# A change to a kernel

A Trainium2 kernel in raw Bass. Each change is traced through the code before it is run; then its result is given, and at the end why.

## The inputs

From the reference program:

~~~python
kernel_name = 'mk_seq_preln_d2_jaxref_r8_461a20'
~~~

The reference program's inputs, by name, type and shape:

~~~text
L0_attn_resid_pre: float32 [2, 1024, 256]
L0_attn_Wq: float32 [2048, 256]
L0_attn_Wk: float32 [2048, 256]
L0_attn_Wv: float32 [2048, 256]
L0_attn_Wo: float32 [256, 2048]
L0_ffn_w_gate_up: float32 [2048, 256]
L0_ffn_w_proj: float32 [256, 1024]
L1_attn_in_proj_weight: float32 [1024, 256]
L1_attn_conv1d_weight: float32 [512, 4]
L1_attn_x_proj_weight: float32 [160, 512]
L1_attn_dt_proj_weight: float32 [512, 128]
L1_attn_dt_proj_bias: float32 [512]
L1_attn_A_log: float32 [512, 16]
L1_attn_D: float32 [512]
L1_attn_out_proj_weight: float32 [256, 512]
L1_ffn_w_gate: float32 [256, 1024]
L1_ffn_w_up: float32 [256, 1024]
L1_ffn_w_down: float32 [1024, 256]
~~~

## The kernel

This version passes the check below. Parts that the changes do not touch are left out, as marked.

~~~python
import math
from contextlib import ExitStack
import numpy as np
import concourse.bass as bass
from concourse import mybir
F32 = mybir.dt.float32
F32R = mybir.dt.float32r
BF16 = mybir.dt.bfloat16
ACT = mybir.ActivationFunctionType
ALU = mybir.AluOpType
AX_X = mybir.AxisListType.X
P = 128
BANK = 512
B, S, D = 2, 1024, 256
KD = D // P
TILES = S // P
H, DH = 16, 128
# ... lines 18 to 25 left out
QUAD = 4
UNITS = 2 * B * TILES // QUAD
# ... lines 28 to 30 left out
LN_EPS = 1e-5
# ... lines 32 to 34 left out
def program(nc, x_in, slopes_in, wqk_in, wv_in, wo_in, wgu0_in, wp0_in, win_in, wx_in, wdt_in,
            wout_in, vec_in, alog_in, wgu1_in, wdn1_in, out):
    ctx = ExitStack()
    with ctx:
        def sem(name):
            return ctx.enter_context(nc.semaphore(name))
        def dram(name, shape, dt):
            return nc.dram_tensor(name, shape, dt).ap()
        def place(stack, name, shape, dt=F32):
            return stack.enter_context(nc.sbuf_tensor(name, shape, dt))
        x = place(ctx, "x", [P, B * TILES, D])
        ident = place(ctx, "ident", [P, P])
        ident_bf = place(ctx, "ident_bf", [P, P], BF16)
        half_neg = place(ctx, "half_neg", [P, TILES])
# ... lines 49 to 58 left out
        ps = ctx.enter_context(nc.psum_tensor("ps", [P, 8, BANK], F32))
# ... lines 60 to 65 left out
        PLACES = 3
# ... lines 67 to 138 left out
        dn_hi = place(mem, "dn_hi", [P, KF, D], F32R)
        dn_lo = place(mem, "dn_lo", [P, KF, D], F32R)
        f_mem = ExitStack()
        f_xn = place(f_mem, "f_xn", [P, 2, D])
        f_xh = place(f_mem, "f_xh", [P, 2, D], F32R)
        f_xl = place(f_mem, "f_xl", [P, 2, D], F32R)
        f_sg = place(f_mem, "f_sg", [P, 2, BANK])
        f_h = place(f_mem, "f_h", [P, 2, F])
        f_hh = place(f_mem, "f_hh", [P, 2, F], F32R)
        f_hl = place(f_mem, "f_hl", [P, 2, F], F32R)
# ... lines 149 to 154 stand in the diff
        g_xl = place(mem, "g_xl", [P, 2, KD, BANK], F32R)
        g_sg = place(mem, "g_sg", [P, 2, BANK])
        g_h = place(mem, "g_h", [P, 2, 4, BANK])
# ... lines 158 to 164 left out
        m_u = place(uy_mem, "m_u", [P, DT, S])
        m_y = place(uy_mem, "m_y", [P, DT, S])
# ... lines 167 to 180 left out
        m_xh0 = place(pre, "m_xh0", [P, KD, S], F32R)
        m_xl0 = place(pre, "m_xl0", [P, KD, S], F32R)
# ... lines 183 to 196 left out
        m_e = m_uT[:, :, :, :].rearrange("p h t c -> p (h t c)").rearrange("p (e n) -> p e n", n=S)
        m_xn1 = m_uT[:, 0, :, :]
# ... lines 199 to 205 stand in the diff
        q_in, q_cast, q_step, q_absd, q_tp, q_ev_act, q_ev_dve, a_exp = (sem(n) for n in (
            "q_in", "q_cast", "q_step", "q_abs", "q_transposed", "q_evacuated_act", "q_evacuated_dve", "a_exp"))
        pool_const = sem("pool_const")
        n_stat, n_mv, n_eps, n_rstd, n_xn, n_tp, n_hi, n_lo = (sem(n) for n in (
            "n_stat", "n_mv", "n_eps", "n_rstd", "n_xn", "n_transposed", "n_hi", "n_lo"))
# ... lines 211 to 242 left out
        def phase_end(eng, me, number):
            eng.drain().then_inc(ends[me], 1)
            for other in ends:
                if other != me:
                    eng.wait_ge(ends[other], number)
# ... lines 248 to 250 left out
            return 2 * (n % 2)
        def unit(b, half, it, v, e):
# ... lines 253 to 259 stand in the diff
        EXP_ROWS = (0, 1, 2, 3, 4, 5, 6, 7, 12, 13, 8, 9, 10, 11, 14, 15)
        USES = ("s12", "v1", "out1", "s13", "s10", "s8", "s11", "s9", "qk0", "s14", "qk1", "s15",
# ... lines 262 to 264 left out
        def has(name, begin, last):
            if begin and name == "out1":
                return False
            return not last or name == "out0" or (name[0] != "q" and USES.index(name) < HALF)
        def s_count(p, name, last=False):
            mine = [n for n in USES[:USES.index(name) + 1] if n[0] in "qs" and has(n, False, last)]
            return p * 20 + (FIRST_S + len(mine))
        def copy_count(p, name, last=False):
# ... lines 273 to 277 left out
        def _(sp):
# ... lines 279 to 324 left out
            with sp.Fori(0, PAIRS - 2) as q:
# ... lines 326 to 332 left out
            phase_end(sp, "sp", PH_A)
            at = 0
            for src, cols in ((win_in, KD * 2 * DI), (wx_in, DT * (DR + 2 * DN)), (wdt_in, DI), (wout_in, DT * D)):
# ... lines 336 to 342 stand in the diff
                sp.wait_ge(m_bc_out, 16 * (b + 1))
                sp.wait_ge(m_sp, 5 * DT * (b + 1))
                for half in range(2):
                    with sp.Fori(0, DN // RING) as it:
# ... lines 347 to 355 left out
            rows = wdn1_in.rearrange("(q e) (h c d) -> c q e h d", e=4, c=4, d=D)
            for c in range(4):
                sp.dma_start(raw[c * 32:(c + 1) * 32, NGU:NQ].rearrange("q (e h d) -> q e h d", e=4, d=D),
                             rows[c]).then_inc(fw_in, 16)
# ... lines 360 to 365 left out
        def pe_norm(pe, n, xn, bank0=0):
            for half in range(2):
                for k in range(KD):
                    for t in range(4):
                        if k == 0:
                            pe.wait_ge(n_xn, TILES * n + 4 * half + t + 1)
                        mm = nc.tensor.transpose(ps[:, bank0 + 2 * half + k, t * P:(t + 1) * P],
                                                 xn[:, 4 * half + t, k * P:(k + 1) * P], ident[:, :])
                    mm.then_inc(n_tp, 1)
        def pe_free(pe, p, pos, begin=False, last=False):
# ... lines 376 to 392 left out
        def pe_qk(pe, p, b, m, pos):
            pe.wait_ge(w_lo_s, p + 1)
            u, kind = m // 2, m % 2
            for c in range(2):
                bank = ps[:, s_bank(pos) + c, :]
# ... lines 398 to 403 left out
        def pe_v(pe, p, b, m, pos):
            pe.wait_ge(wv_lo_s, p + 1)
            for t in range(4):
                tok = (4 * m + t) * P
                cols = ps[:, s_bank(pos) + t // 2, (t % 2) * 2 * DH:(t % 2 + 1) * 2 * DH]
# ... lines 409 to 449 left out
        def pe_product(pe, p, idx):
# ... lines 451 to 457 left out
            for i, (a, w) in enumerate(((0, 0), (0, 1), (1, 0))):
                if a:
                    pe.wait_ge(pt_read, p * 24 + (idx + 1 + 2))
                cols = (edge_hi, edge_lo)[a][:, :] if r0 == 3 else (pt_hi, pt_lo)[a][:, idx % PLACES, c0:BANK]
# ... lines 462 to 464 left out
        def pe_out(pe, p, m, pos):
            pe.wait_ge(wo_lo_s, p + 1)
            pe.wait_ge(z_read, p * 4 + (3 + m + 2))
            for t in range(4):
                tok = (4 * m + t) * P
                cols = ps[:, s_bank(pos) + t // 2, (t % 2) * D:(t % 2 + 1) * D]
# ... lines 471 to 475 left out
        def pe_attention(pe):
# ... lines 477 to 490 left out
            def body(p, b, nb, begin=False):
                last = nb is None
                for pos, name in enumerate(USES):
                    if pos % 2 == 0:
                        pe_transposes(pe, p, pos)
                        pe_transposes(pe, p, pos + 1)
                    if has(name, begin, last):
                        pe_free(pe, p, pos, begin, last)
                        use(p, b, nb, pos)
                    if pos:
                        pe_product(pe, p, pos - 1)
                    elif not begin:
                        pe_product(pe, p - 1, 2 * HALF - 1)
# ... lines 504 to 522 left out
            pe.wait_ge(n_lo, 8)
# ... lines 524 to 533 left out
        def pe_quant(pe):
            for n in range(12):
                if n >= 4:
                    pe.wait_ge((q_ev_act, q_ev_dve)[n % 2], (n - 4) // 2 + 1)
                bank = ps[:, n % 4, :].bitcast(BF16)
                for i in range(4):
                    if n < 8:
                        k, r = n // 4, 4 * (n % 4)
                        off = (r + i) * D + k * P
                    else:
                        blk = 2 * (n - 8) + i // 2
# ... lines 545 to 550 stand in the diff
                    pe.wait_ge(f_xn_s, p * 2 + (j + 1))
                    for k in range(KD):
                        mm = nc.tensor.transpose(ps[:, 4, j * D + k * P:j * D + (k + 1) * P],
                                                 f_xn[:, j, k * P:(k + 1) * P], ident[:, :])
                    mm.then_inc(f_xt, 1)
            def gate_up(p, j):
                pe.wait_ge(f_xt_lo, p + 1)
                for c in range(2):
                    s = 2 * j + c
                    pe.wait_ge(f_hd, p * 4 + (s + 1))
                    for half in range(2):
                        seq = [(a, w, k) for a, w in passes(True) for k in range(KD)]
                        for i, (a, w, k) in enumerate(seq):
                            mm = nc.tensor.matmul(ps[:, 2 * (s % 2) + half, :],
                                                  (f_xh, f_xl)[a][:, j, k * P:(k + 1) * P],
                                                  gu_hi[:, k, half * F + c * BANK:half * F + (c + 1) * BANK],
                                                  start=(i == 0), stop=(i == len(seq) - 1))
                    mm.then_inc(f_gu, 1)
            def hidden_t(p, j):
                for q in range(2):
                    pe.wait_ge(f_ht_lo, p * 4 + (2 * j + q + 1))
                    pe.wait_ge(f_hd, p * 4 + (2 * j + q + 1 + 2))
                    for i in range(4):
                        blk = 4 * q + i
                        mm = nc.tensor.transpose(ps[:, 5 + q, i * P:(i + 1) * P],
                                                 f_h[:, j, blk * P:(blk + 1) * P], ident[:, :])
                    mm.then_inc(f_ht, 1)
            def down(p, j):
                pe.wait_ge(f_ht_lo, p * 4 + (2 * j + 2 + 2))
                pe.wait_ge(f_res, p * 2 + (j + 2))
                seq = [(a, w, k) for a, w in passes(True) for k in range(KF)]
                for i, (a, w, k) in enumerate(seq):
                    mm = nc.tensor.matmul(ps[:, 7, j * D:(j + 1) * D], (f_hh, f_hl)[a][:, j, k * P:(k + 1) * P],
                                          dn_hi[:, k, :], start=(i == 0), stop=(i == len(seq) - 1))
                mm.then_inc(f_dn, 1)
            def body(p, begin=False, end=False):
                gate_up(p, 0)
                if not begin:
                    hidden_t(p - 1, 1)
                    down(p - 1, 0)
                gate_up(p, 1)
                if not end:
                    xt(p + 1)
                hidden_t(p, 0)
                if not begin:
                    down(p - 1, 1)
            xt(0)
            pe.wait_ge(q_ev_act, 6)
            pe.wait_ge(q_ev_dve, 6)
            body(0, begin=True)
# ... lines 601 to 607 stand in the diff
        def parts_of(u):
            if u < UNITS - 1:
                return ((0, BANK, 4 * u),)
# ... lines 611 to 622 left out
        def pe_sparse(pe):
            def gate_up(u, e, part=0):
# ... lines 625 to 639 left out
            def down(u, t):
# ... lines 641 to 665 left out
            for part in range(2):
                for e in range(4):
                    gate_up(UNITS - 1, e, part)
                    if e % 2:
                        down(UNITS - 3, 2 * part + e // 2)
            for u in (UNITS - 2, UNITS - 1):
                for t in range(QUAD):
                    down(u, t)
        def pe_in_proj(pe, b, e, c, bank):
            hi, lo = m_x[b]
            seq = [(a, w, k) for a, w in passes() for k in range(KD)]
            for i, (a, w, k) in enumerate(seq):
                mm = nc.tensor.matmul(ps[:, bank, :], (win_hi, win_lo)[w][:, k, e * P:(e + 1) * P],
# ... lines 679 to 689 stand in the diff
                for part, (lo_c, hi_c) in enumerate(((0, DR), (DR, DR + 2 * DN))):
                    for c in range(2):
# ... lines 692 to 696 left out
                                                  stop=(k == DT - 1 and (a, w) == (1, 0)))
                        if k == DT - 1:
# ... lines 699 to 704 stand in the diff
                pe_norm(pe, B + 1, m_xn1, 4)
            for k in range(1, DT):
                x_proj(k)
            pe.wait_ge(m_in_read, 16 * (b + 1))
            pe.wait_ge(n_lo, 4 * (B + 2))
# ... lines 710 to 786 left out
        def pe_mamba_out(pe, b, ks, tiles=range(TILES)):
            for k in ks:
                pe.wait_ge(y_lo, DT * b + k + 1)
            for t in tiles:
                seq = [(a, w, k) for k in ks for a, w in passes()]
                for i, (a, w, k) in enumerate(seq):
                    mm = nc.tensor.matmul(ps[:, 4 * b + t // 2, (t % 2) * D:(t % 2 + 1) * D],
# ... lines 794 to 799 left out
        def _(pe):
            pe.wait_ge(pool_const, 4)
            pe_attention(pe)
# ... lines 803 to 812 stand in the diff
            pe_in_x(pe, 1, range(4))
            pe.wait_ge(y_skip, DT)
            pe_mamba_out(pe, 0, (0, 1))
            pe_in_x(pe, 1, range(4, 8))
# ... lines 817 to 825 left out
        def act_norm(act, n, hi, bank0=0):
            for half in range(2):
                for k in range(KD):
                    act.wait_ge(n_tp, 4 * n + 2 * half + k + 1)
                    nc.scalar.activation(hi[:, k, half * BANK:(half + 1) * BANK], ps[:, bank0 + 2 * half + k, :],
                                         ACT.Copy).then_inc(n_hi, 1)
        def act_attention(act):
            flat4, flat3 = "p a b c -> p (a b c)", "p a b -> p (a b)"
            def split_qk(p):
                act.wait_ge(w_in, p * 16 + 16)
                nc.scalar.activation(wqk_hi[:, :, :, :].rearrange(flat4), wqk_raw[:, :, :, :].rearrange(flat4),
                                     ACT.Copy).then_inc(w_hi_s, 1)
            def split_v(p):
                act.wait_ge(wv_in_s, p * 16 + 16)
                nc.scalar.activation(wv_hi[:, :, :].rearrange(flat3), wv_raw[:, :, :].rearrange(flat3),
                                     ACT.Copy).then_inc(w_hi_s, 1)
            def split_out(p):
                act.wait_ge(wo_in_s, p * 16 + 16)
                act.wait_ge(o_full, p * 2)
                nc.scalar.activation(wo_hi[:, :, :].rearrange(flat3), wo_raw[:, :, :].rearrange(flat3),
                                     ACT.Copy).then_inc(wo_hi_s, 1)
# ... lines 847 to 883 left out
            def body(p, b, begin=False, two_on=True, last=False):
# ... lines 885 to 981 left out
            nc.scalar.activation(v_hi[:, 0:4, :].rearrange("p t n -> p (t n)"),
                                 ps[:, 2:4, :].rearrange("p a n -> p (a n)"), ACT.Copy).then_inc(v_split, 1)
# ... lines 984 to 1007 left out
            return parts
        def act_ffn_weights(act, chunks):
# ... lines 1010 to 1015 stand in the diff
                nc.scalar.activation(f_xh[:, :, :].rearrange("p j d -> p (j d)"), ps[:, 4, :],
                                     ACT.Copy).then_inc(f_xt_hi, 1)
            def silu(p, s):
                act.wait_ge(f_gu, p * 4 + (s + 1))
                nc.scalar.activation(f_sg[:, s % 2, :], ps[:, 2 * (s % 2), :], ACT.Silu).then_inc(f_silu, 1)
            def after(p, j):
                act.wait_ge(f_hd, p * 4 + (2 * j + 2 + 2))
                if j == 1:
                    act.wait_ge(f_ss, p * 2 + 1)
                act.wait_ge(f_ssp, p * 2 + (j + 1))
                nc.scalar.activation(f_sq[:, j, :], f_h[:, j, :], ACT.Square,
                                     accum_out=f_ssq[:, j:j + 1]).then_inc(f_ss, 1)
            def ht_hi(p, j):
                for q in range(2):
                    act.wait_ge(f_ht, p * 4 + (2 * j + q + 1))
                    nc.scalar.activation(f_hh[:, j, q * BANK:(q + 1) * BANK], ps[:, 5 + q, :],
                                         ACT.Copy).then_inc(f_ht_hi, 1)
            def body(p, begin=False, end=False):
                silu(p, 0)
                silu(p, 1)
                if not begin:
                    ht_hi(p - 1, 1)
                after(p, 0)
                silu(p, 2)
                silu(p, 3)
                if not end:
                    xt_hi(p + 1)
                ht_hi(p, 0)
                after(p, 1)
            xt_hi(0)
            body(0, begin=True)
# ... lines 1047 to 1054 stand in the diff
                nc.scalar.activation(g_xh[:, q % 2, k, :], turned_rows(q, k), ACT.Copy).then_inc(g_xh_s, 1)
        def act_sparse(act):
            def silu(u, e, part=0):
                lo, hi, first = parts_of(u)[part]
                n = first + e
                act.wait_ge(g_gu, n + 1)
                if n >= 2:
                    act.wait_ge(g_hd, n - 1)
                nc.scalar.activation(g_sg[:, n % 2, 0:hi - lo], ps[:, 2 * (n % 2), 0:hi - lo],
                                     ACT.Silu).then_inc(g_silu, 1)
# ... lines 1065 to 1070 left out
            def h_hi(u, c):
                toks = slice(c * BANK // 2, (c + 1) * BANK // 2)
                act.wait_ge(g_sp, 2 * u + c + 1)
                nc.scalar.activation(g_hh[:, u % 2, :, toks], g_h[:, u % 2, :, toks], ACT.Copy).then_inc(g_hh_s, 1)
# ... lines 1075 to 1089 left out
            final = UNITS - 1
# ... lines 1091 to 1101 left out
        def mamba_weights():
            flat3 = "p k n -> p (k n)"
            parts, at = [], 0
            for hi, lo, cols in ((win_hi, win_lo, KD * 2 * DI), (wx_hi, wx_lo, DT * (DR + 2 * DN)),
                                 (wdt_hi, wdt_lo, DI), (wout_hi, wout_lo, DT * D)):
                flat = (lambda t: t[:, :]) if hi is wdt_hi else (lambda t: t[:, :, :].rearrange(flat3))
                parts.append((raw[:, at:at + cols], flat(hi), flat(lo)))
                at += cols
            return parts
        def act_mamba_weights(act):
            act.wait_ge(mw_in, 64)
            for whole, hi, _ in mamba_weights():
                nc.scalar.activation(hi, whole, ACT.Copy).then_inc(mw_hi, 1)
        def act_in_x(act, b, e):
            if e == 0:
                act.wait_ge(m_pad, b + 1)
            if e >= 2:
# ... lines 1119 to 1125 stand in the diff
                                     scale=conv_w[:, e * DC + DC - 1:e * DC + DC]).then_inc(m_in_read, 1)
        def act_mamba_pre(act, b):
            for e in range(DT):
# ... lines 1129 to 1131 left out
                nc.scalar.activation(xc_hi[:, e, :], m_xc[:, e, :], ACT.Copy).then_inc(m_xc_hi, 1)
                if e < 2:
                    act_in_x(act, b, e + 2)
                if e == 2 and b == 0:
                    act_norm(act, B + 1, m_xh1, 4)
            act_table(act, ACT.Exp)
            for c in range(2):
                act.wait_ge(m_xd_full, 4 * b + c + 1)
                nc.scalar.activation(m_dl_h[:, c * BANK:(c + 1) * BANK], ps[:, 2 * c, :],
                                     ACT.Copy).then_inc(m_xd_read, 1)
            for c in range(2):
                act.wait_ge(m_xd_full, 4 * b + 2 + c + 1)
                nc.scalar.activation(m_bc[:, c * BANK:(c + 1) * BANK], ps[0:2 * DN, 2 * c + 1, :],
                                     ACT.Copy).then_inc(m_xd_read, 1)
# ... lines 1146 to 1211 left out
        def act_y_hi(act, b, tiles):
            for e in tiles:
                act.wait_ge(yz_done, DT * b + e + 1)
                nc.scalar.activation(m_yh[:, e, :], m_xc[:, e, :], ACT.Copy).then_inc(y_hi, 1)
# ... lines 1216 to 1218 left out
        def act_quant(act):
            for n in range(0, 12, 2):
                act.wait_ge(q_tp, n + 1)
                nc.scalar.activation(quant_bank(n), ps[:, n % 4, :].bitcast(BF16)[:, 0:BANK],
                                     ACT.Copy).then_inc(q_ev_act, 1)
        @block.scalar
        def _(act):
# ... lines 1226 to 1228 left out
            act_attention(act)
            phase_end(act, "act", PH_A)
# ... lines 1231 to 1238 stand in the diff
            act_mamba_scan(act, 0)
            act_in_x(act, 1, 0)
# ... lines 1241 to 1255 left out
        def dve_norm_stats(dve, n, b):
            for t in range(TILES):
                nc.vector.bn_stats(stats[:, t, :], x[:, b * TILES + t, :]).then_inc(n_stat, 1)
            for t in range(TILES):
                dve.wait_ge(n_stat, TILES * n + t + 1)
                nc.vector.bn_aggr(mv[:, t, :], stats[:, t, :]).then_inc(n_mv, 1)
        def dve_norm_xn(dve, n, b, xn):
            dve.wait_ge(n_rstd, n + 1)
            for t in range(TILES):
                nc.vector.tensor_scalar(xn[:, t, :], x[:, b * TILES + t, :], mv[:, t, 0:1], rstd[:, t:t + 1],
                                        ALU.subtract, ALU.mult).then_inc(n_xn, 1)
        def dve_norm_lo(dve, n, lo, hi, bank0=0):
            for half in range(2):
                for k in range(KD):
                    dve.wait_ge(n_hi, 4 * n + 2 * half + k + 1)
                    cols = slice(half * BANK, (half + 1) * BANK)
                    nc.vector.tensor_tensor(lo[:, k, cols], ps[:, bank0 + 2 * half + k, :],
                                            hi[:, k, cols].bitcast(F32), ALU.subtract).then_inc(n_lo, 1)
        def dve_attention(dve):
# ... lines 1275 to 1329 left out
            def z_rest(p, u, g):
                dve.wait_ge(z_split, p * 4 + (2 * u + g + 1))
                cols = slice(g * BANK, (g + 1) * BANK)
                nc.vector.tensor_tensor(z_lo[:, u, cols], ps[:, 6 + g, :], z_hi[:, u, cols].bitcast(F32),
                                        ALU.subtract).then_inc(z_read, 1)
            def residual(p, b, m, pos):
                dve.wait_ge(o_full, p * 2 + (m + 1))
                dve.wait_ge(o_added, p * 2 + m)
                rows = x[:, b * TILES + 4 * m:b * TILES + 4 * m + 4, :].rearrange("p t d -> p (t d)")
                nc.vector.tensor_tensor(rows, ps[:, s_bank(pos):s_bank(pos) + 2, :].rearrange("p a n -> p (a n)"), rows,
                                        ALU.add).then_inc(o_added, 1)
# ... lines 1341 to 1344 left out
            def q_parts(p, b):
                n = Q_COLS[b]
                step = [0]
# ... lines 1348 to 1353 left out
                def after():
                    dve.wait_ge(q_step, p * 10 + step[0])
# ... lines 1356 to 1385 left out
            def body(p, b, nb, begin=False, before=None, one_on=True):
# ... lines 1387 to 1518 left out
            with dve.Fori(1, PAIRS - 1) as it:
                body(it, 0, 0)
            body(PAIRS - 1, 0, 1)
            body(PAIRS, 1, 1, before=0)
            with dve.Fori(PAIRS + 1, LAST_PAIR) as it:
                body(it, 1, 1)
            body(LAST_PAIR, 1, None, one_on=False)
            z_rest(LAST_PAIR, 1, 1)
            residual(LAST_PAIR, 1, 1, 0)
        def dve_mamba_residual(dve, b):
            for i in range(TILES // 2):
# ... lines 1530 to 1535 stand in the diff
                    row = x[:, bass.ds(p * 2 + j, 1), :].rearrange("p o d -> p (o d)")
                    nc.vector.bn_stats(stats[:, j, :], row).then_inc(f_stat, 1)
                for j in range(2):
                    dve.wait_ge(f_stat, p * 2 + (j + 1))
                    dve.sem_inc(seen, 1)
                    nc.vector.bn_aggr(mv[:, j, :], stats[:, j, :]).then_inc(f_mv, 1)
            def norm(p):
                for j in range(2):
                    row = x[:, bass.ds(p * 2 + j, 1), :].rearrange("p o d -> p (o d)")
                    dve.wait_ge(f_rstd, p + 1)
                    nc.vector.tensor_scalar(f_xn[:, j, :], row, mv[:, j, 0:1], rstd[:, j:j + 1],
                                            ALU.subtract, ALU.mult).then_inc(f_xn_s, 1)
            def xt_lo(p):
                dve.wait_ge(f_xt_hi, p + 1)
                nc.vector.tensor_tensor(f_xl[:, :, :].rearrange("p j d -> p (j d)"), ps[:, 4, :],
                                        f_xh[:, :, :].bitcast(F32).rearrange("p j d -> p (j d)"),
                                        ALU.subtract).then_inc(f_xt_lo, 1)
            def hidden(p, s):
                j, c = s // 2, s % 2
                dve.wait_ge(f_silu, p * 4 + (s + 1))
                nc.vector.tensor_tensor(f_h[:, j, c * BANK:(c + 1) * BANK], ps[:, 2 * (s % 2) + 1, :],
                                        f_sg[:, s % 2, :], ALU.mult).then_inc(f_hd, 1)
            def ht_lo(p, j):
                for q in range(2):
                    dve.wait_ge(f_ht_hi, p * 4 + (2 * j + q + 1))
                    cols = slice(q * BANK, (q + 1) * BANK)
                    nc.vector.tensor_tensor(f_hl[:, j, cols], ps[:, 5 + q, :], f_hh[:, j, cols].bitcast(F32),
                                            ALU.subtract).then_inc(f_ht_lo, 1)
            def residual(p, j):
                row = x[:, bass.ds(p * 2 + j, 1), :].rearrange("p o d -> p (o d)")
                dve.wait_ge(f_dn, p * 2 + (j + 1))
# ... lines 1567 to 1587 stand in the diff
            norm_stats(0)
            dve_quant(dve)
            norm(0)
            xt_lo(0)
            body(0, begin=True)
# ... lines 1593 to 1602 stand in the diff
        def dve_sparse_stats(dve, q):
            for t in range(QUAD):
                nc.vector.bn_stats(stats[:, t, :], x[:, QUAD * q + t, :]).then_inc(g_stat, 1)
            for t in range(QUAD):
                dve.wait_ge(g_stat, QUAD * q + t + 1)
                nc.vector.bn_aggr(mv[:, t, :], stats[:, t, :]).then_inc(g_mv, 1)
        def dve_sparse_norm(dve, q):
            dve.wait_ge(g_rstd, q + 1)
            dve.wait_ge(g_xt, 2 * q)
            for t in range(QUAD):
                nc.vector.tensor_scalar(g_xn[:, t, :], x[:, QUAD * q + t, :], mv[:, t, 0:1], rstd[:, t:t + 1],
                                        ALU.subtract, ALU.mult).then_inc(g_xn_s, 1)
        def dve_sparse_rows_lo(dve, q):
            for k in range(KD):
                dve.wait_ge(g_xh_s, 2 * q + k + 1)
                nc.vector.tensor_tensor(g_xl[:, q % 2, k, :], turned_rows(q, k), g_xh[:, q % 2, k, :].bitcast(F32),
                                        ALU.subtract).then_inc(g_xl_s, 1)
        def dve_sparse(dve):
            def hidden(u, e, part=0):
                lo, hi, first = parts_of(u)[part]
                n = first + e
                dve.wait_ge(g_silu, n + 1)
                nc.vector.tensor_tensor(g_h[:, u % 2, e, lo:hi], ps[:, 2 * (n % 2) + 1, 0:hi - lo],
                                        g_sg[:, n % 2, 0:hi - lo], ALU.mult).then_inc(g_hd, 1)
            def selection(u):
                step = [STEPS * u]
# ... lines 1629 to 1631 left out
                def settle():
                    dve.wait_ge(g_step, step[0])
# ... lines 1634 to 1665 left out
            def residual(q, i):
                dve.wait_ge(g_dn, 2 * q + i + 1)
                rows = x[:, QUAD * q + 2 * i:QUAD * q + 2 * i + 2, :].rearrange("p t d -> p (t d)")
                nc.vector.tensor_tensor(rows, ps[:, 6 + i, :], rows, ALU.add).then_inc(g_res, 1)
# ... lines 1670 to 1699 left out
            final = UNITS - 1
# ... lines 1701 to 1727 left out
        def dve_mamba_weights(dve):
            for n, (whole, hi, lo) in enumerate(mamba_weights()):
                dve.wait_ge(mw_hi, n + 1)
                nc.vector.tensor_tensor(lo, whole, hi.bitcast(F32), ALU.subtract).then_inc(mw_lo, 1)
# ... lines 1732 to 1735 left out
        def dve_mamba_pre(dve, b):
            def conv(e):
                dve.wait_ge(m_in_read, 16 * b + 4 * (e + 1))
                for w in range(DC - 1):
                    if w:
                        dve.wait_ge(m_tap, (DC - 2) * (DT * b + e) + w)
                    nc.vector.scalar_tensor_tensor(m_delta[:, e, :], m_xp[:, e % 2, w:w + S],
                                                   conv_w[:, e * DC + w:e * DC + w + 1], m_delta[:, e, :], ALU.mult,
                                                   ALU.add).then_inc(m_tap if w < DC - 2 else m_conv, 1)
            def xc_low(e):
                dve.wait_ge(m_xc_hi, DT * b + e + 1)
                nc.vector.tensor_tensor(xc_lo[:, e, :], m_xc[:, e, :], xc_hi[:, e, :].bitcast(F32),
                                        ALU.subtract).then_inc(m_xc_lo, 1)
# ... lines 1749 to 1757 stand in the diff
            xc_low(3)
            if b == 0:
                dve_norm_lo(dve, B + 1, m_xl1, m_xh1, 4)
            for c in range(2):
                dve.wait_ge(m_xd_read, 4 * b + c + 1)
                cols = slice(c * BANK, (c + 1) * BANK)
                nc.vector.tensor_tensor(m_dl_l[:, cols], ps[:, 2 * c, :], m_dl_h[:, cols].bitcast(F32),
                                        ALU.subtract).then_inc(m_xd_lo, 1)
# ... lines 1766 to 1870 left out
        def _(dve):
            dve.sem_inc(f_res, 2)
            dve.sem_inc(f_ht_lo, 2)
            dve.sem_inc(f_hd, 2)
            dve.sem_inc(scan_done, 4)
# ... lines 1876 to 1888 stand in the diff
            dve_mamba_pre(dve, 1)
            dve_mamba_scan(dve, 1)
# ... lines 1891 to 1893 left out
        def pool_norm(pool, n):
            pool.wait_ge(n_mv, TILES * (n + 1))
            nc.gpsimd.tensor_scalar(rstd[:, :], mv[:, :, 1], LN_EPS, None, ALU.add).then_inc(n_eps, 1)
            pool.wait_ge(n_eps, n + 1)
            nc.gpsimd.tensor_tensor(rstd[:, :], rstd[:, :], half_neg[:, :], ALU.pow).then_inc(n_rstd, 1)
        def pool_attention(pool):
# ... lines 1900 to 1905 left out
            def norm(p, k):
                at, n = causal_row(k)
                pool.wait_ge(recip_done, row_count(p, k, EXP_ROWS))
                pool.sem_inc(seen, 1)
                nc.gpsimd.tensor_scalar(prob[:, at:at + n], prob[:, at:at + n], rinv[:, k:k + 1], 1.0,
                                        ALU.mult, ALU.mult).then_inc(norm_done, 1)
            def body(p, last=False):
# ... lines 1913 to 1954 left out
            for k in range(4):
                norm(0, k)
            clip(0, 7)
            norm(0, 4)
            with pool.Fori(0, LAST_PAIR) as it:
                body(it)
            body(LAST_PAIR, last=True)
        def pool_ffn(pool, n_bodies):
            def norm(p):
                pool.wait_ge(f_mv, p * 2 + 2)
                pool.sem_inc(seen, 1)
# ... lines 1966 to 1975 stand in the diff
                    nc.gpsimd.tensor_scalar(f_inv[:, j:j + 1], f_ssq[:, j:j + 1], 1.0 / F, RMS_EPS,
                                            ALU.mult, ALU.add).then_inc(f_ssp, 1)
                    pool.wait_ge(f_ssp, p * 2 + (j + 1 + 2))
# ... lines 1979 to 1986 stand in the diff
                pool.wait_ge(g_mv, QUAD * (q + 1))
                pool.wait_ge(g_xn_s, QUAD * q)
                nc.gpsimd.tensor_scalar(rstd[:, 0:QUAD], mv[:, 0:QUAD, 1], LN_EPS, None, ALU.add).then_inc(g_eps, 1)
                pool.wait_ge(g_eps, q + 1)
                nc.gpsimd.tensor_tensor(rstd[:, 0:QUAD], rstd[:, 0:QUAD], half_neg[:, 0:QUAD],
                                        ALU.pow).then_inc(g_rstd, 1)
        def pool_mamba_scan(pool, b):
            for half in range(2):
                with pool.Fori(0, DN // RING) as it:
                    for v in range(RING):
                        pool.wait_ge(c_in[v], it * 16 + ((2 * b + half) * (DN // RING) * 16 + 16))
                        for e in range(2):
                            pool.wait_ge(scan_done, unit(b, half, it, v, e) + 5)
                            state = m_h[:, 2 * (v % 2) + e, :]
                            nc.gpsimd.tensor_tensor(state, state, m_C[:, v, :], ALU.mult).then_inc(hc_done, 1)
        @block.gpsimd
        def _(pool):
            nc.gpsimd.memset(ident[:, :], 0.0).then_inc(pool_const, 1)
# ... lines 2005 to 2009 left out
            nc.gpsimd.memset(half_neg[:, :], -0.5).then_inc(pool_const, 1)
# ... lines 2011 to 2017 left out
            nc.gpsimd.affine_select(out=ramp[:, :], in_=ramp[:, :], compare_op=ALU.is_ge, fill=MASKED,
                                    base=S - P, pattern=[[-1, S]], channel_multiplier=1).then_inc(pool_const, 1)
# ... lines 2020 to 2027 stand in the diff
            pool_sparse(pool)
def _alibi_slopes(n):
    start = 2 ** (-2 ** (-(math.log2(n) - 3)))
    return [start * start ** i for i in range(n)]
def kernel(L0_attn_resid_pre, L0_attn_Wq, L0_attn_Wk, L0_attn_Wv, L0_attn_Wo, L0_ffn_w_gate_up, L0_ffn_w_proj,
# ... lines 2033 to 2037 left out
    def rows(w):
# ... lines 2039 to 2072 left out
~~~

## The check

Each version is built for the chip and then run in the instruction-level simulator with its race detector on. The run must end, and the outputs must be finite and agree with the reference within bounds. A version can fail by a data race, a semaphore race, a deadlock, NaN or inf, wrong values, a read of memory that it has not written, or a refusal by the build. The simulator fills memory that was never written with NaN and refuses most reads of bytes that still belong to an earlier tile.

## Change 1, to the kernel above

~~~diff
--- before.py
+++ after.py
@@ -149,6 +149,9 @@
         f_sq = place(f_mem, "f_sq", [P, 2, F])
         f_ssq = place(f_mem, "f_ssq", [P, 2])
         f_inv = place(f_mem, "f_inv", [P, 2])
+        m_stats = place(f_mem, "m_stats", [P, TILES, 6])
+        m_mv = place(f_mem, "m_mv", [P, TILES, 2])
+        m_rstd = place(f_mem, "m_rstd", [P, TILES])
         f_mem.close()
         g_xn = place(mem, "g_xn", [P, QUAD, D])
         g_xh = place(mem, "g_xh", [P, 2, KD, BANK], F32R)
@@ -199,7 +202,7 @@
         m_x = ((m_xh0, m_xl0), (m_xh1, m_xl1))
         m_da = m_y
         m_uB = m_u[:, :, :].rearrange("p a n -> p (a n)").rearrange("p (r t c) -> p r t c", r=2, c=2 * P)
-        m_xn = m_y[:, 0:2, :].rearrange("p a n -> p (a n)").rearrange("p (t d) -> p t d", d=D)
+        m_xn = m_u[:, 0:2, :].rearrange("p a n -> p (a n)").rearrange("p (t d) -> p t d", d=D)
         ends = {e: sem(f"{e}_phases") for e in ("sp", "pe", "act", "dve", "pool")}
         seen = sem("seen")
         x_in_s, const_in = (sem("x_in0"), sem("x_in1")), sem("const_in")
@@ -253,7 +256,7 @@
             return it * (2 * RING) + ((2 * b + half) * HALF_UNITS + 2 * v + e)
         def drive(e):
             return ps[:, 4 + 2 * e:6 + 2 * e, :].rearrange("p a n -> p (a n)")
-        PH_A, PH_F0 = range(1, 3)
+        PH_A = 1
         STEPS = 8
         LOAD_ROWS = (4, 6, 5, 1, 0, 2, 3, 7, 12, 13, 10, 8, 11, 9, 14, 15)
         MASK_ROWS = (4, 0, 1, 2, 5, 3, 6, 7, 12, 13, 8, 10, 11, 9, 14, 15)
@@ -336,7 +339,6 @@
                 sp.dma_start(raw[:, at:at + cols], src).then_inc(mw_in, 16)
                 at += cols
             sp.wait_ge(mw_in, 64)
-            phase_end(sp, "sp", PH_F0)
             for b in range(B):
                 sp.wait_ge(m_xd_read, 4 * (b + 1))
                 sp.dma_start(bc_dram[2 * DN * b:2 * DN * (b + 1), :], m_bc[:, :]).then_inc(m_bc_out, 16)
@@ -545,6 +547,14 @@
                         off = NGU + (i % 2) * F + blk * P
                     mm = nc.tensor.transpose(bank[:, i * P:(i + 1) * P], q_out[:, off:off + P], ident_bf[:, :])
                 mm.then_inc(q_tp, 1)
+        def pe_first_norm(pe, step):
+            half, k = step // 2, step % 2
+            pe.wait_ge(n_xn, TILES * B + 4 * half + 4)
+            pe.wait_ge(n_lo, 4 * B + step)
+            for t in range(4):
+                mm = nc.tensor.transpose(ps[:, 4, t * P:(t + 1) * P],
+                                         m_xn[:, 4 * half + t, k * P:(k + 1) * P], ident[:, :])
+            mm.then_inc(n_tp, 1)
         def pe_ffn(pe, n_bodies):
             def xt(p):
                 for j in range(2):
@@ -601,7 +611,16 @@
             with pe.Fori(1, n_bodies - 1) as it:
                 body(it)
             final = n_bodies - 1
-            body(final, end=True)
+            gate_up(final, 0)
+            hidden_t(final - 1, 1)
+            down(final - 1, 0)
+            pe_first_norm(pe, 0)
+            gate_up(final, 1)
+            pe_first_norm(pe, 1)
+            hidden_t(final, 0)
+            pe_first_norm(pe, 2)
+            down(final - 1, 1)
+            pe_first_norm(pe, 3)
             hidden_t(final, 1)
             down(final, 0)
             down(final, 1)
@@ -679,11 +698,13 @@
                                       (hi, lo)[a][:, k, c * BANK:(c + 1) * BANK],
                                       start=(i == 0), stop=(i == len(seq) - 1))
             mm.then_inc(m_in_full, 1)
+        def in_bank(b, n):
+            return n if b == 0 else 4 + n % 4
         def pe_in_x(pe, b, chunks):
             for n in chunks:
-                if n >= 4:
+                if b and n >= 4:
                     pe.wait_ge(m_in_read, 16 * b + 2 * (n - 3))
-                pe_in_proj(pe, b, n // 2, n % 2, 4 + n % 4)
+                pe_in_proj(pe, b, n // 2, n % 2, in_bank(b, n))
         def pe_mamba_pre(pe, b):
             def x_proj(k):
                 pe.wait_ge(m_xc_lo, DT * b + k + 1)
@@ -699,6 +720,8 @@
                             mm.then_inc(m_xd_full, 1)
             if b:
                 pe.wait_ge(m_o_added, TILES // 2 * b)
+            else:
+                pe.wait_ge(m_in_read, 8)
             x_proj(0)
             if b == 0:
                 pe.wait_ge(m_in_read, 16)
@@ -803,10 +826,12 @@
             phase_end(pe, "pe", PH_A)
             pe_quant(pe)
             pe_ffn(pe, B * TILES // 2)
-            phase_end(pe, "pe", PH_F0)
-            pe_norm(pe, B, m_xn)
             pe.wait_ge(n_lo, 4 * (B + 1))
-            pe_in_x(pe, 0, range(8))
+            pe.wait_ge(f_hd, 2 * B * TILES + 2)
+            pe_in_x(pe, 0, range(4))
+            pe.wait_ge(f_ht_lo, 2 * B * TILES + 2)
+            pe.wait_ge(f_res, B * TILES + 2)
+            pe_in_x(pe, 0, range(4, 8))
             pe_mamba_pre(pe, 0)
             pe_mamba_scan(pe, 0)
             pe.wait_ge(scan_done, 4 + 2 * HALF_UNITS)
@@ -1010,6 +1035,10 @@
             for i in chunks:
                 whole, hi, _ = weight_chunks()[i]
                 nc.scalar.activation(hi, whole, ACT.Copy).then_inc(fw_hi, 1)
+        def act_first_norm(act, step):
+            half, k = step // 2, step % 2
+            act.wait_ge(n_tp, 4 * B + step + 1)
+            nc.scalar.activation(m_xh0[:, k, half * BANK:(half + 1) * BANK], ps[:, 4, :], ACT.Copy).then_inc(n_hi, 1)
         def act_ffn(act, n_bodies):
             def xt_hi(p):
                 act.wait_ge(f_xt, p * 2 + 2)
@@ -1047,8 +1076,20 @@
             act_mamba_weights(act)
             with act.Fori(1, n_bodies - 1) as it:
                 body(it)
-            body(n_bodies - 1, end=True)
-            ht_hi(n_bodies - 1, 1)
+            final = n_bodies - 1
+            silu(final, 0)
+            silu(final, 1)
+            ht_hi(final - 1, 1)
+            after(final, 0)
+            act_first_norm(act, 0)
+            silu(final, 2)
+            silu(final, 3)
+            act_first_norm(act, 1)
+            ht_hi(final, 0)
+            act_first_norm(act, 2)
+            after(final, 1)
+            act_first_norm(act, 3)
+            ht_hi(final, 1)
         def act_sparse_rows_hi(act, q):
             for k in range(KD):
                 act.wait_ge(g_xt, 2 * q + k + 1)
@@ -1119,7 +1160,7 @@
                 act.wait_ge(m_conv, DT * b + e - 1)
             for c in range(2):
                 act.wait_ge(m_in_full, 16 * b + 2 * e + c + 1)
-                bank = ps[:, 4 + (2 * e + c) % 4, :]
+                bank = ps[:, in_bank(b, 2 * e + c), :]
                 nc.scalar.activation(m_xp[:, e % 2, DC - 1 + c * BANK:DC - 1 + (c + 1) * BANK], bank,
                                      ACT.Copy).then_inc(m_in_read, 1)
                 nc.scalar.activation(m_delta[:, e, c * BANK:(c + 1) * BANK], bank, ACT.Copy,
@@ -1231,8 +1272,6 @@
             act_quant(act)
             nc.scalar.activation(negA[:, :], negA[:, :], ACT.Exp).then_inc(a_exp, 1)
             act_ffn(act, B * TILES // 2)
-            phase_end(act, "act", PH_F0)
-            act_norm(act, B, m_xh0)
             act_in_x(act, 0, 0)
             act_in_x(act, 0, 1)
             act_mamba_pre(act, 0)
@@ -1530,6 +1569,23 @@
                 dve.wait_ge(m_o_full, TILES * b + 2 * i + 2)
                 rows = x[:, b * TILES + 2 * i:b * TILES + 2 * i + 2, :].rearrange("p t d -> p (t d)")
                 nc.vector.tensor_tensor(rows, ps[:, 4 * b + i, :], rows, ALU.add).then_inc(m_o_added, 1)
+        def dve_first_stats(dve, tiles):
+            for t in tiles:
+                nc.vector.bn_stats(m_stats[:, t, :], x[:, t, :]).then_inc(n_stat, 1)
+            for t in tiles:
+                dve.wait_ge(n_stat, TILES * B + t + 1)
+                nc.vector.bn_aggr(m_mv[:, t, :], m_stats[:, t, :]).then_inc(n_mv, 1)
+        def dve_first_xn(dve, tiles):
+            dve.wait_ge(n_rstd, B + 1)
+            for t in tiles:
+                nc.vector.tensor_scalar(m_xn[:, t, :], x[:, t, :], m_mv[:, t, 0:1], m_rstd[:, t:t + 1],
+                                        ALU.subtract, ALU.mult).then_inc(n_xn, 1)
+        def dve_first_norm(dve, step):
+            half, k = step // 2, step % 2
+            cols = slice(half * BANK, (half + 1) * BANK)
+            dve.wait_ge(n_hi, 4 * B + step + 1)
+            nc.vector.tensor_tensor(m_xl0[:, k, cols], ps[:, 4, :], m_xh0[:, k, cols].bitcast(F32),
+                                    ALU.subtract).then_inc(n_lo, 1)
         def dve_ffn(dve, n_bodies):
             def norm_stats(p):
                 for j in range(2):
@@ -1567,21 +1623,22 @@
                 dve.wait_ge(f_inv_s, p * 2 + (j + 1))
                 nc.vector.scalar_tensor_tensor(row, ps[:, 7, j * D:(j + 1) * D], f_inv[:, j:j + 1], row,
                                                ALU.mult, ALU.add).then_inc(f_res, 1)
-            def body(p, begin=False, end=False):
+            def body(p, begin=False, first_rows=False):
                 hidden(p, 0)
-                if not end:
-                    norm_stats(p + 1)
+                norm_stats(p + 1)
+                if first_rows:
+                    dve_first_stats(dve, range(4))
                 hidden(p, 1)
+                if first_rows:
+                    dve_first_stats(dve, range(4, TILES))
                 if not begin:
                     ht_lo(p - 1, 1)
-                if not end:
-                    norm(p + 1)
+                norm(p + 1)
                 if not begin:
                     residual(p - 1, 0)
                 hidden(p, 2)
                 hidden(p, 3)
-                if not end:
-                    xt_lo(p + 1)
+                xt_lo(p + 1)
                 ht_lo(p, 0)
                 if not begin:
                     residual(p - 1, 1)
@@ -1593,10 +1650,24 @@
             dve.wait_ge(a_exp, 1)
             nc.vector.tensor_scalar(negA[:, :], negA[:, :], -1.0, None, ALU.mult)
             dve_mamba_weights(dve)
-            with dve.Fori(1, n_bodies - 1) as it:
+            final = n_bodies - 1
+            with dve.Fori(1, final - 1) as it:
                 body(it)
-            final = n_bodies - 1
-            body(final, end=True)
+            body(final - 1, first_rows=True)
+            hidden(final, 0)
+            dve_first_xn(dve, range(4))
+            hidden(final, 1)
+            dve_first_xn(dve, range(4, TILES))
+            ht_lo(final - 1, 1)
+            residual(final - 1, 0)
+            dve_first_norm(dve, 0)
+            hidden(final, 2)
+            hidden(final, 3)
+            dve_first_norm(dve, 1)
+            ht_lo(final, 0)
+            dve_first_norm(dve, 2)
+            residual(final - 1, 1)
+            dve_first_norm(dve, 3)
             ht_lo(final, 1)
             residual(final, 0)
             residual(final, 1)
@@ -1749,9 +1820,13 @@
             conv(0)
             conv(1)
             xc_low(0)
+            if b == 0:
+                dve_norm_stats(dve, B + 1, 1)
             conv(2)
             if b:
                 dve_mamba_residual(dve, b - 1)
+            else:
+                dve_norm_xn(dve, B + 1, 1, m_xn1)
             xc_low(1)
             conv(3)
             xc_low(2)
@@ -1876,13 +1951,8 @@
             dve_attention(dve)
             phase_end(dve, "dve", PH_A)
             dve_ffn(dve, B * TILES // 2)
-            phase_end(dve, "dve", PH_F0)
-            dve_norm_stats(dve, B, 0)
-            dve_norm_xn(dve, B, 0, m_xn)
-            dve_norm_lo(dve, B, m_xl0, m_xh0)
             dve_pad(dve)
-            dve_norm_stats(dve, B + 1, 1)
-            dve_norm_xn(dve, B + 1, 1, m_xn1)
+            dve.wait_ge(f_res, B * TILES + 2)
             dve_mamba_pre(dve, 0)
             dve_mamba_scan(dve, 0)
             dve_mamba_post(dve, 0)
@@ -1966,10 +2036,17 @@
                 nc.gpsimd.tensor_scalar(rstd[:, 0:2], mv[:, 0:2, 1], LN_EPS, None, ALU.add).then_inc(f_eps, 1)
                 pool.wait_ge(f_eps, p + 1)
                 nc.gpsimd.tensor_tensor(rstd[:, 0:2], rstd[:, 0:2], half_neg[:, 0:2], ALU.pow).then_inc(f_rstd, 1)
-            def body(p, last):
+            def first_rows():
+                pool.wait_ge(n_mv, TILES * (B + 1))
+                nc.gpsimd.tensor_scalar(m_rstd[:, :], m_mv[:, :, 1], LN_EPS, None, ALU.add).then_inc(n_eps, 1)
+                pool.wait_ge(n_eps, B + 1)
+                nc.gpsimd.tensor_tensor(m_rstd[:, :], m_rstd[:, :], half_neg[:, :], ALU.pow).then_inc(n_rstd, 1)
+            def body(p, last, rows=False):
                 if not last:
                     norm(p + 1)
                 for j in range(2):
+                    if rows and j == 1:
+                        first_rows()
                     pool.wait_ge(f_ss, p * 2 + (j + 1))
                     pool.wait_ge(f_res, p * 2 + (j + 1))
                     pool.sem_inc(seen, 1)
@@ -1979,8 +2056,9 @@
                     nc.gpsimd.tensor_tensor(f_inv[:, j:j + 1], f_inv[:, j:j + 1], half_neg[:, 0:1],
                                             ALU.pow).then_inc(f_inv_s, 1)
             norm(0)
-            with pool.Fori(0, n_bodies - 1) as it:
+            with pool.Fori(0, n_bodies - 2) as it:
                 body(it, False)
+            body(n_bodies - 2, False, rows=True)
             body(n_bodies - 1, True)
         def pool_sparse(pool):
             for q in range(UNITS // 2):
@@ -2020,8 +2098,6 @@
             pool_attention(pool)
             phase_end(pool, "pool", PH_A)
             pool_ffn(pool, B * TILES // 2)
-            phase_end(pool, "pool", PH_F0)
-            pool_norm(pool, B)
             pool_norm(pool, B + 1)
             for b in range(B):
                 pool_mamba_scan(pool, b)
~~~

### Trace

1. Diff in order.
 - `m_stats`, `m_mv`, `m_rstd` join `f_mem`: 192+64+32 = 288 bytes a partition.
 - `m_xn` moves from `m_y` to `m_u[:, 0:2]`.
 - `PH_F0` and its five `phase_end` calls go.
 - `pe_first_norm`, `act_first_norm`, `dve_first_norm` use bank 4, `n_tp`, `n_hi`, `n_lo`.
 - The last FFN body is unrolled on PE, ACT and DVE with norm steps between its parts.
 - `in_bank` gives banks 0..7 for b=0 and 4..7 for b=1; `x_proj(0)` gains `m_in_read, 8`.
 - PE gains waits on `f_hd`, `f_ht_lo`, `f_res`.
 - DVE: `dve_first_stats`, `dve_first_xn`; the batch 1 norm moves into `dve_mamba_pre`.
 - Pool: `first_rows` in body 6; its loop shortens by one.

2. Trips. `n_bodies` is 8. DVE now runs body 0, Fori 1..5, body 6 with `first_rows`, then final 7. Pool runs 0..5, then 6 with `rows`, then 7. PE and ACT run 0, 1..6, then 7. Every FFN index is covered once; `norm_stats(7)`, `norm(7)` and `xt_lo(7)` sit in DVE body 6, `xt(7)` in PE body 6, `xt_hi(7)` in ACT body 6.

3. Is bank 4 free at `pe_first_norm(0)`? Its last FFN user is `xt(7)`, read by ACT `xt_hi(7)` and then DVE `xt_lo(7)`. `gate_up(7, 0)` waits `f_xt_lo` 8 earlier on PE, so both reads are over. Step s waits `n_lo` 8+s, which needs DVE's read of step s-1, itself after ACT's through `n_hi`. Steps 0..3 each fill 4×128 = 512 fp32, one whole bank. No two engines meet there.

4. Do the counts agree? `n_xn` stands at 16 after attention's two norms; steps 0 and 1 ask for 20, steps 2 and 3 for 24, matching two groups of four. `n_stat` goes 16+t+1, `n_mv` reaches 24 for `first_rows`, `n_eps` and `n_rstd` reach 3. The batch 1 norm (n=3) then takes `n_stat` 25..32, `n_mv` 32, `n_rstd` 4. `n_tp`, `n_hi`, `n_lo` go 9..12. One engine increments each, in order, so no wait can be met by a foreign increment.

5. Could the interleaving lock? Trace of the final body, initial offsets removed:
 - PE `gate_up(7,0)` needs hidden(6,2) and (6,3); `hidden_t(6,1)` and `down(6,0)` need `ht_lo(6,0)` and residual(5,1). All lie in DVE body 6.
 - DVE hidden(7,0), xn 0..3 (`n_rstd` 3), hidden(7,1), xn 4..7. Pool's `first_rows` comes after j=0 of body 6, which needs `f_ss` 13 (`after(6,0)`) and residual(5,0). `n_mv` 24 comes from body 6 before any wait on that result.
 - ACT silu 0 and 1, `ht_hi(6,1)`, `after(7,0)` (hidden(7,1) and pool body 6 j=0), then norm step 0 after `n_tp` 9, which PE issues after `down(6,0)`.
 - DVE `ht_lo(6,1)`, residual(6,0), step 0; PE `gate_up(7,1)` needs only hidden(7,0..1), and PE step 1 needs `n_lo` 9.
 - ACT silu 2 and 3, step 1; DVE hidden 2 and 3, step 1; PE `hidden_t(7,0)` needs `ht_lo(6,1)`.
 - PE step 2 needs `n_lo` 10; ACT `ht_hi(7,0)` then step 2; DVE `ht_lo(7,0)` then step 2.
 - PE `down(6,1)` needs residual(6,0); DVE residual(6,1) follows it; PE step 3 needs `n_lo` 11, which precedes residual(6,1) on DVE.
 - ACT `after(7,1)` needs pool body 6 j=1, which needs residual(5,1). Then step 3 and `ht_hi(7,1)`.
 Every wait points at something earlier, so the order runs out.

6. Does `dve_first_stats` read finished x? It reads tiles 0..7, written by residual(0..3). In body 5 residual(4,1) waits `f_dn` 10; PE's `down(4,1)` had waited `f_res` 11, that is nine residuals, past all eight needed. The Trainium skill warns that a DVE read after a DVE write needs a semaphore; here it arrives through PE. Batch 1 tiles: `dve.wait_ge(f_res, 18)` is all sixteen residuals, before `dve_norm_stats(dve, B + 1, 1)`.

7. What did the removed barrier protect? PE's banks: `f_hd` 34 is 32 hidden parts, freeing 0..3 (each hidden follows its silu); `f_ht_lo` 34 frees 5 and 6; `f_res` 18 frees 7; `n_lo` 12 frees 4. So `pe_in_x` chunks 0..3 and 4..7 land on free banks.

8. Weights after the barrier: `win_lo` is written in `dve_mamba_weights`, before the DVE loop. PE reads it after `n_lo` 12, increments of much later DVE instructions. The Trainium skill gives VectorE a strict FIFO queue whose next op does not start before the pipe empties, unless it is not held. Is that enough? DVE itself received later PE results many bodies on; the weights' completion lies far behind. `win_hi` is covered by DVE's wait on `mw_hi`. `negA` closes the same way towards ACT.

9. ACT's `act_in_x(0, 0)` writes `m_xp` and `m_delta`, possibly over FFN buffers. It waits `m_pad` 1, issued on DVE after residual(7,1), and `m_in_full`, after all of PE's downs. Pool's last `f_inv` precedes residual(7,1). No FFN user is left. SP's next act waits `m_xd_read` 4, later still.

10. Banks at `x_proj(0)`, b=0: it writes 0..3. `m_in_read` 8 is four increments for each of e=0,1, so banks 0..3 have been read. Then `m_in_read` 16 frees 4..7 for `pe_norm(pe, B + 1, m_xn1, 4)`. ACT reads through the same `in_bank`.

11. Moved batch 1 norm: DVE `conv(2)` needs `m_in_read` 12, given by ACT after `m_xc_hi` of e=0. `dve_norm_xn` needs pool `n_rstd` 4, fed by the stats placed before `conv(2)`. ACT's `act_norm` after e=2 needs PE's transposes, which need `n_xn` and `m_in_read` 16 (ACT, after e=1). DVE `xc_low(3)` comes later. No cycle. `mv` and `rstd` are rewritten only after `norm(7)`, on the same chain.

12. Placement: `m_u`, `m_xh0`, `m_xl0` are now written while FFN buffers live. Where `uy_mem` and `pre` lie is in left-out lines; nothing printed shows an overlap, and the shift from `m_y` to `m_u` fits 2048 fp32 exactly. The new `f_mem` tiles are written before read: stats, then `m_mv`, then `m_rstd`, with `half_neg` of matching width 8. The 288 bytes sit inside the larger `g_` footprint that follows.

13. Weighing: the counts, banks and orders close. The riskiest new access is DVE's write of `m_xn` into `m_u` (with `m_xh0` beside it) during the last FFN body, whose neighbours are unseen; bank 4's reuse is closed by `pe.wait_ge(n_lo, 4 * B + step)` and the earlier `f_xt_lo` wait. The forecast is a pass, with the unseen placement as the remaining doubt.

Verdict before the run: it passes the check (chance of passing: 77 in 100).

### Result

The version passed the check. It also gave the right result on a Trainium2 chip.

## Why change 1 passed

A near version failed with a data race:

~~~text
RaceCondition: Single-core race (core 0)
READ(x) without proper synchronization with prior op WRITE(x) which is DVE instruction #1833, but this READ is only synchronized with DVE instructions through #1832.
Prior Instruction I-11696 : DVE TensorScalarPtr wait:S[f_inv]>=16 out=[dt.float32@x_set+3840:[[4096, 128], [1, 256]]] in=[dt.float32@ps_set+3840:[[4096, 128], [1, 256]], dt.float32@f_inv_set+1:[[2, 128], [1, 1]], dt.float32@x_set+3840:[[4096, 128], [1, 256]]] op0=AluOpType.mult reverse0=False op1=AluOpType.add reverse1=False apply_transpose=False is_tensor_scalar_addr=False is_scalar_tensor_tensor=True is_tensor_tensor_scan=False negate_second_output=False  update:S[f_res]++1
[cut]
~~~

From that version to this one:

~~~diff
--- before.py
+++ after.py
@@ -1821,7 +1821,11 @@
             conv(1)
             xc_low(0)
+            if b == 0:
+                dve_norm_stats(dve, B + 1, 1)
             conv(2)
             if b:
                 dve_mamba_residual(dve, b - 1)
+            else:
+                dve_norm_xn(dve, B + 1, 1, m_xn1)
             xc_low(1)
             conv(3)
@@ -1949,6 +1953,5 @@
             dve_ffn(dve, B * TILES // 2)
             dve_pad(dve)
-            dve_norm_stats(dve, B + 1, 1)
-            dve_norm_xn(dve, B + 1, 1, m_xn1)
+            dve.wait_ge(f_res, B * TILES + 2)
             dve_mamba_pre(dve, 0)
             dve_mamba_scan(dve, 0)
~~~

The weakest place is batch 1's norm, which reads `x` after the FFN residuals without the removed `phase_end(dve, "dve", PH_F0)`, whose `eng.drain()` protected it in the earlier passing kernel.

In the near version `dve_norm_stats(dve, B + 1, 1)` stood right after `dve_pad(dve)`. The message names DVE instruction #1833, a write at `x_set+3840` that waits `S[f_inv]>=16`. Since 3840 = 15·256, this is tile 15, the last `residual(final, 1)`. The reader is cut off; likely it is `bn_stats` of tile 8+7. Both run on DVE, but queue order is not completion, and the Trainium skill says a same-engine read after write needs a semaphore.

This version has `dve.wait_ge(f_res, B * TILES + 2)`: 18 is the initial `dve.sem_inc(f_res, 2)` plus sixteen residuals. The stats now also follow `conv(0)` and `conv(1)`, whose `m_in_read` waits come from ACT, fed by PE; PE waits the same `f_res` value before its chunks 4..7, and `conv(1)` needs only chunks 0..3. The direct wait is thus the plain cover. The move without it, and the wait without the move, were not run.

Batch 0's stats read tiles 0..7; `down(4, 1)` waited for `f_res` 11, nine residuals, and DVE's `f_dn` wait carries that back.

The trace in hindsight. The forecast was right. Step 6 decided it: it asked for completion of the residuals, not queue order, and cited the `f_res` 18 line, which the near version lacks. Step 8 argued from distance ("lies far behind"), but PE does hold a semaphore wait there, on `n_lo` 12 posted by much later DVE instructions; the near message counts synchronization "through" a DVE instruction number and refuses a read whose waits stop short of the write, so it does not speak against that step. Step 9 leans on the unseen body of `dve_pad`. Step 12 rested on left-out placement; the printed `g_` buffers sum to 40960 bytes against 43312 in `f_mem`, so "larger" needs the unseen ones. The pass settles these doubts for the check, and the chip gave the right result.

To carry over. When a phase barrier with a drain is removed, check each engine's reads of what it wrote itself just before the barrier, such as the last residual tile, and name the semaphore wait that now covers the final write.
